# A change to a kernel

A Trainium2 kernel in raw Bass. Each change is traced through the code before it is run; then its result is given, and at the end why.

## The inputs

From the reference program:

~~~python
kernel_name = 'mk_conv_attn_hybrid_d4_conv_nhwc128_r4_1b296e'
~~~

The reference program's inputs, by name, type and shape:

~~~text
x: float32 [16, 56, 56, 32]
L0_conv_w_qkv: float32 [32, 384]
L0_conv_pos_emb: float32 [13, 13]
L0_conv_w_out: float32 [128, 32]
L0_conv_b_out: float32 [32]
L1_conv_router: float32 [64, 10, 32]
L1_conv_bo_time: float32 [32]
L1_conv_bo_send: float32 [32]
L1_conv_bo_recv: float32 [32]
L1_conv_g1: float32 [32]
L1_conv_be1: float32 [32]
L1_conv_g2: float32 [32]
L1_conv_be2: float32 [32]
L1_conv_g3: float32 [32]
L1_conv_be3: float32 [32]
L1_conv_g4: float32 [32]
L1_conv_be4: float32 [32]
L1_conv_W1a: float32 [32, 128]
L1_conv_b1a: float32 [128]
L1_conv_W2a: float32 [128, 32]
L1_conv_b2a: float32 [32]
L1_conv_W1b: float32 [32, 128]
L1_conv_b1b: float32 [128]
L1_conv_W2b: float32 [128, 32]
L1_conv_b2b: float32 [32]
L2_attn_W_Q: float32 [32, 32]
L2_attn_W_K: float32 [32, 32]
L2_attn_W_V: float32 [32, 32]
L2_ffn_gate_w: float32 [16, 32]
L2_ffn_gate_b: float32 [16]
L2_ffn_weight1: float32 [16, 33, 128]
L2_ffn_weight2: float32 [16, 129, 32]
L3_attn_Wq: float32 [32, 32]
L3_attn_Wk: float32 [32, 32]
L3_attn_Wv: float32 [32, 32]
L3_ffn_gate_w: float32 [16, 32]
L3_ffn_gate_b: float32 [16]
L3_ffn_weight1: float32 [16, 33, 128]
L3_ffn_weight2: float32 [16, 129, 32]
~~~

## The kernel

This version passes the check below. Parts that the changes do not touch are left out, as marked.

~~~python
from contextlib import ExitStack
import concourse.bass as bass
from concourse import mybir
from concourse.alu_op_type import AluOpType as ALU
class Shared:
    pass
F32, BF16, I32 = mybir.dt.float32, mybir.dt.bfloat16, mybir.dt.int32
ACT = mybir.ActivationFunctionType
AX = mybir.AxisListType
P = 128
C = 32
S = 56 * 56
NT = -(-S // P)
LAST = S - (NT - 1) * P
NEG = -1e30
def make_constants(nc, ctx):
    def sb(name, shape, dt):
        return ctx.enter_context(nc.sbuf_tensor(name, shape, dt))
    k = Shared()
    k.ident = sb("ident", [P, P], F32)
    k.ident_bf = sb("ident_bf", [P, P], BF16)
    k.mask_qk = sb("mask_qk", [P, P], BF16)
# ... lines 23 to 25 left out
    with nc.Block() as block:
        @block.gpsimd
        def _(pool):
            nc.gpsimd.memset(k.ident[:], 0.0).then_inc(made, 1)
            nc.gpsimd.memset(k.mask_qk[:], 0.0).then_inc(made, 1)
# ... lines 31 to 45 left out
            nc.gpsimd.tensor_copy(k.ident_bf[:], k.ident[:]).then_inc(made, 1)
# ... lines 47 to 50 left out
def token_stats(nc, m, eps, tag):
# ... lines 52 to 54 left out
    with ExitStack() as ctx:
# ... lines 56 to 66 left out
        with nc.Block() as block:
            @block.vector
            def _(dve):
                def sum_squares(g):
                    dve.wait_ge(squared, g + 1)
                    nc.vector.tensor_reduce(var[:, g * W:(g + 1) * W], sq[:, g % 2], AX.X,
                                            ALU.add).then_inc(var_summed, 1)
                for g in range(NG):
                    nc.vector.tensor_reduce(mean[g], tok[g], AX.X, ALU.add).then_inc(summed, 1)
# ... lines 76 to 80 left out
                    nc.vector.tensor_tensor(cent[:, g % 2], tok[g], mean[g][:, :, None].to_broadcast([P, W, C]),
# ... lines 82 to 88 left out
                nc.vector.reciprocal(m.rstd[:, 0:m.NB, :].rearrange("p b t -> p (b t)"), sd[:]).then_inc(pad_done, 1)
                nc.vector.memset(m.mean[:, m.NB, :], 0.0).then_inc(pad_done, 1)
                nc.vector.memset(m.rstd[:, m.NB, :], 1.0).then_inc(pad_done, 1)
# ... lines 92 to 97 left out
                        act.wait_ge(var_summed, g - 1)
                    nc.scalar.activation(sq[:, g % 2], cent[:, g % 2], ACT.Square).then_inc(squared, 1)
                act.wait_ge(var_scaled, 1)
                nc.scalar.activation(sd[:], var[:], ACT.Sqrt).then_inc(rooted, 1)
def causal_attention(nc, m, k, wq, wk, wv, tag):
    NB = m.NB
    QB = 512
    NJ = -(-S // QB)
    QT = QB // P
# ... lines 107 to 113 stand in the diff
        return QB if j < TAIL else LAST
    def q_tiles(j):
        return QT if j < TAIL else 1
    def score_banks(j):
        if j == TAIL:
            cuts = [LT * i // 5 for i in range(6)]
            return [[(u, 0, LAST, (u - a) * LAST) for u in range(a, b)] for a, b in zip(cuts, cuts[1:])] + \
                [[(LT, 0, LAST, 0)]]
        d = QT * j
        full = [[(u, 0, QB, 0)] for u in range(d)]
        diagonal = [[(d, 0, QB, 0)], [(d + 1, P, QB, 0)], [(d + 2, 2 * P, QB, 0), (d + 3, 3 * P, QB, 2 * P)]]
# ... lines 125 to 163 stand in the diff
    FINAL = {x: n for n, x in enumerate(y for y in WORK if y[0] == "final")}
    MASK = {n: i for i, n in enumerate(n for n in range(NS) if diagonal(n))}
    def shifts(img, j):
        return 32 * (img * NT + min(QT * (j + 1), NT))
    with ExitStack() as ctx:
        def sb(name, shape, dt=F32):
            return ctx.enter_context(nc.sbuf_tensor(f"{tag}_{name}", shape, dt))
        def pb(name, shape, dt=F32):
            return ctx.enter_context(nc.psum_tensor(f"{tag}_{name}", shape, dt))
        def sem(name):
            return ctx.enter_context(nc.semaphore(f"{tag}_{name}"))
        V = sb("v", [P, 2, NT, C])
        VR = sb("vr", [P, NT, QT, C])
        RES = sb("res", [P, NT, C])
# ... lines 178 to 197 stand in the diff
            def _(sp):
                sp.dma_start(WQ[:], wq).then_inc(w_in, 16)
                sp.dma_start(WK[:], wk).then_inc(w_in, 16)
                sp.dma_start(WV[:], wv).then_inc(w_in, 16)
            @block.tensor
            def _(pe):
                pe.wait_ge(w_in, 48)
                b = k.basis[:, 0:C]
                nc.tensor.matmul(ACC[0:C, 0:C], WQ[:], b, start=True, stop=True).then_inc(w_mm, 1)
# ... lines 207 to 213 stand in the diff
            def _(dve):
                nc.vector.memset(V[:, :, :, 0:1], 1.0)
# ... lines 216 to 232 stand in the diff
        item_full, item_copied, ot_ready = sem("item_full"), sem("item_copied"), sem("ot_ready")
        acc_read, rd_ready, t_added = sem("acc_read"), sem("rd_ready"), sem("t_added")
        with nc.Block() as block:
            @block.sync
            def _(sp):
                for img in range(NB):
                    for j in range(NJ):
                        nq, r = q_tiles(j), rows(QT * j)
                        sp.wait_ge(block_max, img * NJ + j + 1)
# ... lines 242 to 248 stand in the diff
            def _(pool):
                for x in WORK:
                    kind = x[0]
                    if kind == "res":
                        img = x[1]
                        if img:
                            pool.wait_ge(v_ready, img)
                        nc.gpsimd.tensor_tensor(
                            RES[:, :, 1:C], m.T[:, img, :, 1:C],
                            m.mean[:, img, :][:, :, None].to_broadcast([P, NT, C - 1]),
                            ALU.subtract).then_inc(res_ready, 1)
                    elif kind == "vr":
                        img = x[1]
                        pool.wait_ge(res_ready, img + 1)
                        if img:
                            pool.wait_ge(item_full, FILLED[("vT", img - 1, NJ - 1)] + 1)
                        nc.gpsimd.tensor_tensor(
                            VR[:, :, :, 1:C], RES[:, :, None, 1:C].to_broadcast([P, NT, QT, C - 1]),
                            m.rstd[:, img, :][:, :, None, None].to_broadcast([P, NT, QT, C - 1]),
                            ALU.mult).then_inc(vr_ready, 1)
                    elif kind == "v":
                        img = x[1]
                        if img > 1:
                            pool.wait_ge(pv_done, score_at(img - 1, 0))
                        nc.gpsimd.tensor_tensor(
                            V[:, img % 2, :, 1:C], RES[:, :, 1:C],
                            m.rstd[:, img, :][:, :, None].to_broadcast([P, NT, C - 1]),
                            ALU.mult).then_inc(v_ready, 1)
                    elif kind == "score" and x[1] in MASK:
                        n = x[1]
                        bank = SCORES[n][2]
                        r = rows(bank[0][0])
                        e = E[0:r, n % RE, 0:r]
                        pattern = [[1, r]]
                        if len(bank) == 2:
                            e = E[:, n % RE].rearrange("p (a b) -> p a b", b=2 * P)[:, :, 0:P]
# ... lines 285 to 288 left out
                    elif kind == "final":
                        _, img, j = x
                        nq, r = q_tiles(j), rows(QT * j)
                        t = m.T[0:r, img, QT * j:QT * j + nq, :]
                        pool.wait_ge(ot_ready, FINAL[x] + 1)
                        nc.gpsimd.tensor_tensor(t, t, OT[0:r, FINAL[x] % 2, 0:nq], ALU.add).then_inc(t_added, 1)
                pool.wait_ge(t_added, NB * NJ)
            @block.tensor
            def _(pe):
                def bank_free(x):
                    if PLACE[x] < RING:
                        return
# ... lines 301 to 307 stand in the diff
                    else:
                        pe.wait_ge(item_copied, COPIED[old] + 1)
                for x in WORK:
                    kind = x[0]
                    if kind == "score":
                        n = x[1]
                        img, j, bank = SCORES[n]
                        bank_free(x)
                        if n == score_at(img, j):
                            pe.wait_ge(shift_in, shifts(img, j))
                        g0 = C * (n % 2)
                        for u, c0, c1, o in bank:
                            r = rows(u)
                            last = nc.tensor.matmul(bank_of(x)[0:r, o:o + c1 - c0],
                                                    VT[g0:g0 + C, img % 2, u * P:u * P + r],
# ... lines 323 to 358 stand in the diff
                        bank_free(x)
                        if f == 0:
                            pe.wait_ge(vr_ready, img + 1)
# ... lines 362 to 390 stand in the diff
                        first = score_at(img, j)
                        pe.wait_ge(exp_done, n1)
                        masked = [n for n in range(n0, n1) if n in MASK]
                        if masked:
                            pe.wait_ge(mask_done, MASK[masked[-1]] + 1)
                        if n0 == first:
                            pe.wait_ge(v_ready, img + 1)
                            pe.wait_ge(acc_read, FINAL[("final", img, j)])
                        order = [u for bank in score_banks(j) for u, *_ in bank]
# ... lines 400 to 410 stand in the diff
                nc.scalar.preload_act_table(ACT.Exp)
                for x in WORK:
                    kind = x[0]
                    if kind == "score":
                        n = x[1]
                        bank = SCORES[n][2]
                        u, c0, c1, o = bank[-1]
                        r, w = rows(u), o + c1 - c0
                        act.wait_ge(s_full, n + 1)
                        if n >= RE:
                            act.wait_ge(pv_done, n - RE + 1)
                        nc.scalar.activation(E[0:r, n % RE, 0:w], bank_of(x)[0:r, 0:w], ACT.Exp).then_inc(exp_done, 1)
# ... lines 423 to 434 stand in the diff
                        dst = VT if kind == "vT" else QT_
                        act.wait_ge(item_full, FILLED[x] + 1)
                        nc.scalar.copy(dst[:, img % 2, f * QB:f * QB + w], bank_of(x)[:, 0:w]).then_inc(item_copied, 1)
            @block.vector
            def _(dve):
                for x in WORK:
                    if x[0] == "max":
                        n = x[1]
                        img, j, (part, d) = MAXES[n]
                        bank = bank_of(x)
                        mx = MX[:, (img + j) % 2]
# ... lines 446 to 477 stand in the diff
                        md = bank_of(x)[0:r, 0:nq * (C + 1)].rearrange("p (q c) -> p q c", c=C + 1)
                        rd = RD[0:r, FINAL[x] % 2, 0:nq, None]
                        if FINAL[x] >= 2:
                            dve.wait_ge(t_added, FINAL[x] - 1)
                        dve.wait_ge(item_full, FILLED[x] + 1)
                        nc.vector.reciprocal(rd, md[:, :, C:C + 1]).then_inc(rd_ready, 1)
                        dve.wait_ge(rd_ready, FINAL[x] + 1)
                        nc.vector.tensor_tensor(OT[0:r, FINAL[x] % 2, 0:nq], md[:, :, 0:C],
                                                rd.to_broadcast([r, nq, C]),
# ... lines 487 to 489 left out
def rsqrt_steps(nc, y, v, t, step):
    step(nc.vector.tensor_single_scalar(y.bitcast(I32), v.bitcast(I32), 1, ALU.logical_shift_right))
    step(nc.vector.tensor_scalar(y.bitcast(I32), y.bitcast(I32), -1.0, float(MAGIC), ALU.mult, ALU.add))
    for _ in range(3):
# ... lines 494 to 498 left out
def token_mlps(nc, m, k, w, eps, tag):
    QD = 4
    NQ = m.NB // QD
    PAIR = 2 if NQ % 2 == 0 else 1
    QB, TB = 512, 4
    NF = -(-NT // TB)
    W = NT * QD
    def rows(t):
        return P if t < NT - 1 else LAST
    def span(f):
        return QB * f, min(QB * (f + 1), S)
    with ExitStack() as ctx:
        def sb(name, shape, dt=F32):
            return ctx.enter_context(nc.sbuf_tensor(f"{tag}_{name}", shape, dt))
# ... lines 513 to 516 left out
        X = [sb(f"x{s}", [P, NT, QD, C]) for s in range(PAIR)]
# ... lines 518 to 520 left out
        RH, RT_RING, RU = 3, 2, 2
# ... lines 522 to 536 left out
        U = [pb(f"u{i}", [P, QB]) for i in range(RU)]
        OB = pb("ob", [P, QB])
        LOADS = 2 * (4 * QD + 3) + len(ROW)
        w_in, w_mm, w_step = sem("w_in"), sem("w_mm"), sem("w_step")
        with nc.Block() as block:
            @block.sync
            def _(sp):
# ... lines 544 to 555 left out
                for name, t in ROW.items():
                    sp.dma_start(t[:], w[name][None, :].to_broadcast([P, C])).then_inc(w_in, 16)
# ... lines 558 to 560 left out
            def _(pe):
                pe.wait_ge(w_in, 16 * LOADS)
                for i in range(2):
                    nc.tensor.matmul(U[i][:, 0:1], W1[i][0:C, :], BC[i][:], start=True, stop=True).then_inc(w_mm, 1)
            @block.vector
            def _(dve):
# ... lines 567 to 572 left out
                dve.wait_ge(w_mm, 2)
# ... lines 574 to 598 left out
        MLPS = [(s, i) for i in range(2) for s in range(PAIR)]
        NM_ = len(MLPS)
        N = NF * QD
        VS = NL * (4 + RSQRT_STEPS)
        with nc.Fori(0, NQ // PAIR) as o:
            with nc.Block() as block:
                @block.gpsimd
                def _(pool):
# ... lines 607 to 617 left out
                    for n, (s, which) in enumerate(LNS):
                        pool.wait_ge(centred, o * NL + n + 1)
                        nc.gpsimd.tensor_tensor(SQ[s][:], X[s][:], X[s][:], ALU.mult).then_inc(squared, 1)
                        if which in (2, 4):
# ... lines 622 to 637 left out
                            else:
                                nc.gpsimd.tensor_tensor(X[s][:], X[s][:], row[1], ALU.add).then_inc(affine, 1)
# ... lines 640 to 643 left out
                def _(dve):
# ... lines 645 to 649 left out
                    for n, (s, which) in enumerate(LNS):
# ... lines 651 to 657 left out
                        else:
                            mlp = MLPS.index((s, which // 2 - 1))
                            dve.wait_ge(u_read, (o * NM_ + mlp + 1) * NF)
# ... lines 661 to 673 left out
                def _(pe):
                    for q, (s, i) in enumerate(MLPS):
# ... lines 676 to 678 left out
                        def flip(f):
                            if t0 + f >= RT_RING:
                                pe.wait_ge(tr_read, o * (NM_ * NF) + t0 + f - RT_RING + 1)
# ... lines 682 to 688 left out
                        def second(f):
                            lo, hi = span(f)
                            bank = U[(t0 + f) % RU]
                            if t0 + f >= RU:
                                pe.wait_ge(z_done, o * (NM_ * NF) + t0 + f - RU + 1)
                            nc.tensor.matmul(bank[:, 0:hi - lo], DG[i][:], XT[s][:, lo:hi], start=True, stop=False)
                            pe.wait_ge(gelu_done, o * (NM_ * N) + n0 + QD * f + QD)
# ... lines 696 to 700 left out
                        def flip_back(f):
                            pe.wait_ge(z_done, o * (NM_ * NF) + t0 + f + 1)
                            if t0 + f >= 1:
                                pe.wait_ge(u_read, o * (NM_ * NF) + t0 + f)
                            pe.nop(nofuse=True)
                            for t in range(TB * f, min(TB * f + TB, NT)):
                                c0, r = (t % TB) * P, rows(t)
# ... lines 708 to 711 left out
                        for n in range(N):
                            f, b = n // QD, n % QD
                            lo, hi = span(f)
                            if b == 0:
                                if f + 1 < NF:
                                    flip(f + 1)
                                pe.wait_ge(tr_read, o * (NM_ * NF) + t0 + f + 1)
                            if n0 + n >= RH:
                                pe.wait_ge(gelu_done, o * (NM_ * N) + n0 + n - RH + 1)
# ... lines 721 to 729 left out
                def _(act):
                    nc.scalar.preload_act_table(ACT.Gelu)
                    for q, (s, i) in enumerate(MLPS):
                        t0, n0 = q * NF, q * N
                        def take_flip(f):
                            lo, hi = span(f)
                            act.wait_ge(tr_full, o * (NM_ * NF) + t0 + f + 1)
                            nc.scalar.copy(XT[s][:, lo:hi], TR[(t0 + f) % RT_RING][:, 0:hi - lo]).then_inc(tr_read, 1)
                        def take_z(f):
                            lo, hi = span(f)
                            act.wait_ge(u_full, o * (NM_ * NF) + t0 + f + 1)
                            nc.scalar.activation(Z[(t0 + f) % 2][:, 0:hi - lo], U[(t0 + f) % RU][:, 0:hi - lo],
                                                 ACT.Identity, bias=BB[i][:]).then_inc(z_done, 1)
                        def take_out(f):
                            act.wait_ge(ob_full, o * (NM_ * NF) + t0 + f + 1)
# ... lines 745 to 750 left out
                        for n in range(N):
# ... lines 752 to 755 left out
                            act.wait_ge(h_full, o * (NM_ * N) + n0 + n + 1)
                            if b == 0 and t0 + f >= 2:
                                act.wait_ge(u_full, o * (NM_ * NF) + t0 + f - 1)
# ... lines 759 to 770 left out
K = WS * WS
SLOT = 64
HEADS = 4
def window_attention(nc, m, k, wqkvT, pos, w_out, b_out, eps, tag, load=None):
    NB = m.NB
    HK = HEADS * K
# ... lines 777 to 783 left out
    def rows(t):
        return P if t < NT - 1 else LAST
    with ExitStack() as ctx:
        def sb(name, shape, dt=F32):
            return ctx.enter_context(nc.sbuf_tensor(f"{tag}_{name}", shape, dt))
# ... lines 789 to 819 left out
        w_in, w_mm, w_st, w_pl = sem("w_in"), sem("w_mm"), sem("w_st"), sem("w_pl")
        with nc.Block() as block:
            @block.sync
            def _(sp):
                for i, t in enumerate((WQT, WKT, WVT)):
                    sp.dma_start(t[:], wqkvT[i * P:(i + 1) * P, :].rearrange("(h d) c -> d h c", d=C)).then_inc(w_in, 16)
                sp.dma_start(WO[:], w_out.rearrange("(h d) c -> d h c", d=C)).then_inc(w_in, 16)
# ... lines 827 to 860 left out
            def _(pe):
                pe.wait_ge(w_in, 16 * (5 + K))
                for h in range(HEADS):
# ... lines 864 to 866 left out
                    nc.tensor.matmul(YP[0:C, o], WVT[:, h], WO[:, h], start=True, stop=True).then_inc(w_mm, 1)
                pe.wait_ge(w_pl, 17)
                for i in range(2):
                    nc.tensor.matmul(MXB[i][0:K, 0:K], U4[:, 2 * i, :], U4[:, 2 * i + 1, :],
                                     start=True, stop=True).then_inc(w_mm, 1)
                pe.wait_ge(w_st, 10)
                for i in range(4):
                    nc.tensor.transpose(SL[0][0:K, i * K:(i + 1) * K], MSK[BIAS:BIAS + K, i, :],
                                        k.ident[BIAS:BIAS + K, BIAS:BIAS + K]).then_inc(w_mm, 1)
            @block.vector
            def _(dve):
# ... lines 878 to 883 left out
                dve.wait_ge(w_mm, HEADS)
# ... lines 885 to 890 left out
                dve.wait_ge(w_mm, HEADS + 2)
# ... lines 892 to 896 left out
                dve.wait_ge(w_mm, HEADS + 6)
# ... lines 898 to 938 left out
        with nc.Block() as block:
            @block.tensor
            def _(pe):
                def flip(img, base, f, at):
                    pe.wait_ge(yp_read, base + at + 1)
                    if f == 0:
                        pe.wait_ge(xc_ready, img + 1)
                    for t in range(4 * f, min(4 * f + 4, NT)):
                        c0 = (t % 4) * P
# ... lines 948 to 958 left out
                def pairs(banks, par, i, buf, slot):
                    for p in range(NW // 2):
                        bank = banks[p // 2]
                        c0 = (p % 2) * HK
# ... lines 963 to 980 left out
                def weigh(g, par, i, at):
# ... lines 982 to 985 left out
                    for pp in range(NW // 4):
                        c0 = pp * K
                        for h in range(HEADS):
                            for o in range(2):
                                p, o0 = 2 * pp + o, o * SLOT
# ... lines 991 to 1002 left out
                with pe.Fori(0, NB // 2) as pair_of:
                    for par in range(2):
# ... lines 1005 to 1009 left out
                        for i in range(NW):
# ... lines 1011 to 1032 left out
                            if i == NW - 1:
                                weigh(g, par, i, dp_at[("pv", i)])
                                for f in range(NBK):
                                    pe.wait_ge(dp_read, dp_base(g) + dp_at[("back", f)] + 1)
                                    for t in range(16 * f, min(16 * f + 16, NT)):
                                        c0, r = (t % 16) * C, rows(t)
# ... lines 1039 to 1275 left out
def expert_choice(nc, m, k, gate_wT, gate_b, weight1, weight2, tag):
    QD = 4
# ... lines 1278 to 1280 left out
    QB = 512
    CH = -(-S // QB)
    TB = QB // P
    NB4 = -(-NT // TB)
    def rows(t):
        return P if t < NT - 1 else LAST
    def span(f):
        return QB * f, min(QB * (f + 1), S)
    with ExitStack() as ctx:
        def sb(name, shape, dt=F32):
            return ctx.enter_context(nc.sbuf_tensor(f"{tag}_{name}", shape, dt))
# ... lines 1292 to 1305 left out
        SAME = sb("same", [P, QD, C])
        M8 = sb("m8", [P, TOPK])
        NM = sb("nm", [P, 1])
        SUM = sb("sum", [P, 1])
# ... lines 1310 to 1318 left out
        RING = 4
        R = [pb(f"r{i}", [P, QB]) for i in range(RING)]
# ... lines 1321 to 1323 left out
        with nc.Block() as block:
# ... lines 1325 to 1330 left out
            def _(pool):
# ... lines 1332 to 1335 left out
                for h in range(NH):
                    part = SAME[h * 64:(h + 1) * 64]
# ... lines 1338 to 1360 left out
        N_A = len(FILLS)
# ... lines 1362 to 1365 left out
        with nc.Fori(0, NO) as o:
            with nc.Block() as block:
                @block.tensor
                def _(pe):
# ... lines 1370 to 1376 left out
                    for n, (x, h, f) in enumerate(FILLS):
                        free(n)
                        pe.nop(nofuse=True)
                        bank = R[n % RING]
                        lo, hi = span(f)
                        if x == "xT":
                            if f == 0:
                                pe.wait_ge(norm_step, o * NH * 2 + 2 * h + 2)
                            for t in range(TB * f, min(TB * f + TB, NT)):
                                c0, r = (t % TB) * P, rows(t)
# ... lines 1387 to 1394 left out
                        elif x == "wT":
# ... lines 1396 to 1398 left out
                            for t in range(TB * f, min(TB * f + TB, NT)):
                                c0, r = (t % TB) * P, rows(t)
                                last = nc.tensor.transpose(bank[0:r, c0:c0 + P], EX[:, t * P:t * P + r], k.ident[:])
                        else:
# ... lines 1403 to 1429 left out
                            for t in range(TB * f, min(TB * f + TB, NT)):
                                c0, r = (t % TB) * P, rows(t)
# ... lines 1432 to 1437 left out
                def _(act):
                    for n in range(N_A):
                        x, h, f = FILLS[n]
                        bank = R[n % RING]
# ... lines 1442 to 1463 left out
                def _(dve):
# ... lines 1465 to 1507 left out
                    for i in range(N_V):
                        x, h, f = FILLS[N_A + i]
                        bank = R[(N_A + i) % RING]
# ... lines 1511 to 1517 left out
NB = 16
# ... lines 1519 to 1542 left out
def program(nc, a, out):
    with ExitStack() as ctx:
        k = make_constants(nc, ctx)
        m = Shared()
        m.NB = NB
        m.sem = lambda name: ctx.enter_context(nc.semaphore(name))
# ... lines 1549 to 1587 left out
~~~

## The check

Each version is built for the chip and then run in the instruction-level simulator with its race detector on. The run must end, and the outputs must be finite and agree with the reference within bounds. A version can fail by a data race, a semaphore race, a deadlock, NaN or inf, wrong values, a read of memory that it has not written, or a refusal by the build. The simulator fills memory that was never written with NaN and refuses most reads of bytes that still belong to an earlier tile. The race detector takes semaphore waits and drains, with what follows from them, as order. Queue order serves between TensorE's matmuls and transposes, except in the row-tile case below; on another engine it does not order a compute instruction's write after an earlier compute instruction's read, whatever the distance. It also counts as data races, when nothing orders them, two engines on one PSUM bank and 32-partition quadrant, reads included; two matmuls from different row tiles of one tiling mode into one bank and quadrant; and two Pool instructions in which different Q7 cores both read or both write the same 16 partitions, the cores being counted from each operand's start partition. A wait on an engine's compute instruction covers its earlier compute instructions. Most reads of SBUF or PSUM bytes last written under another tensor's name are refused, padding included.

## Change 1, to the kernel above

~~~diff
--- before.py
+++ after.py
@@ -107,7 +107,7 @@
     TAIL = NJ - 1
     LT = NT - 1
     RING, RE = 7, 21
-    LEAD, LAG, BATCH = 28, 6, 8
+    LEAD, LAG, BATCH = 28, 6, 12
     def rows(t):
         return P if t < LT else LAST
     def width(j):
@@ -125,39 +125,59 @@
         return full[:QT] + diagonal + full[QT:]
     def max_banks(j):
         if j == TAIL:
-            return [("tail", c) for c in range(TAIL)] + [("corner", 0)]
-        return [("near", d) for d in range(3)] + [("far", n) for n in range(QT * j)]
+            return [("tail", c) for c in range(TAIL)]
+        return [("near", d) for d in range(2)] + [("far", n) for n in range(QT * j)]
     SCORES = [(img, j, x) for img in range(NB) for j in range(NJ) for x in score_banks(j)]
-    MAXES = [(img, j, x) for img in range(NB) for j in range(NJ) for x in max_banks(j)]
-    NS, NM = len(SCORES), len(MAXES)
-    PER = NS // NB
+    PER = len(SCORES) // NB
     def score_at(img, j):
         return img * PER + sum(len(score_banks(i)) for i in range(j))
     def max_at(img, j):
-        return img * (NM // NB) + sum(len(max_banks(i)) for i in range(j))
+        return img * (NM // NB) + sum(len(max_banks(i)) + 1 for i in range(j))
     def diagonal(n):
         img, j, bank = SCORES[n]
         return bank[-1][0] >= QT * j
-    RANK = {"max": 0, "score": 1, "pv": 2, "acc": 3, "final": 4, "vT": 5, "q": 6, "res": 7, "vr": 8, "v": 9}
-    timed = [(n, ("score", n)) for n in range(NS)]
-    timed += [(n * NS / NM - LEAD, ("max", n)) for n in range(NM)]
+    BATCHES = []
     for img in range(NB):
         for j in range(NJ):
             a, b = score_at(img, j), score_at(img, j + 1)
             parts = -(-(b - a) // BATCH)
             cuts = [a + (b - a) * i // parts for i in range(parts + 1)]
-            timed += [(y - 1 + LAG, ("pv", img, j, x, y)) for x, y in zip(cuts, cuts[1:])]
-            timed += [(b - 1 + LAG, ("acc", img, j)), (b - 1 + LAG + 4, ("final", img, j))]
+            BATCHES += [(y - 1 + LAG, img, j, x, y) for x, y in zip(cuts, cuts[1:])]
+    NS, NM = len(SCORES), NB * sum(len(max_banks(j)) + 1 for j in range(NJ))
+    MAXES, MASK_AT = [], {}
+    def max_time(n):
+        return n * NS / NM - LEAD
+    for img in range(NB):
+        for j in range(NJ):
+            banks = max_banks(j)
+            spots = [(len(MAXES) + i, x[0]) for i in range(len(banks) + 1) for x in BATCHES
+                     if x[0] // 2 == max_time(len(MAXES) + i) // 2 - 1]
+            spot, at = spots[0] if spots else (len(MAXES), max_time(len(MAXES)) - 2)
+            MASK_AT[spot] = at
+            banks.insert(spot - len(MAXES), ("edge", 0))
+            MAXES += [(img, j, x) for x in banks]
+    RANK = {"max": 0, "score": 1, "q": 2, "pv": 3, "acc": 4, "final": 5, "vT": 6, "mask": 7, "res": 8, "vr": 9, "v": 10}
+    timed = [(n, ("score", n)) for n in range(NS)]
+    timed += [(max_time(n), ("max", n)) for n in range(NM)]
+    timed += [(at, ("mask", n)) for n, at in MASK_AT.items()]
+    timed += [(at, ("pv", *x)) for at, *x in BATCHES]
+    for img in range(NB):
+        for j in range(NJ):
+            b = score_at(img, j + 1)
+            later = [at for at, i, jj, x, y in BATCHES if x == b]
+            timed += [(b - 1 + LAG, ("acc", img, j)), (later[0] if later else b + LAG + 3, ("final", img, j))]
         for f in range(NJ):
             at = (img - 1) * PER + (6, 16, 26, 38, 52, 66, 80)[f]
             if img == 0:
-                at = min(max_at(0, f) * NS / NM - LEAD - 8, 2 * f - 20)
+                at = min(max_time(max_at(0, f)) - 8, 2 * f - 20)
+            else:
+                at = min((x[0] for x in BATCHES), key=lambda t: abs(t - at))
             timed += [(at, ("vT", img, f)), (at + 4, ("q", img, f))]
         vr = (img - 2) * PER + 82 if img > 1 else (img - 1) * PER + 1 if img else -LEAD - 20
         v = (img - 1) * PER + 14 if img > 1 else vr
         timed += [(vr, ("res", img)), (vr, ("vr", img)), (v, ("v", img))]
     WORK = [x for at, x in sorted(timed, key=lambda y: (y[0] // 2, RANK[y[1][0]], y[0]))]
-    BANKED = [x for x in WORK if x[0] in ("max", "score", "vT", "q", "final")]
+    BANKED = [x for x in WORK if x[0] in ("mask", "score", "vT", "q", "final") or x[0] == "max" and x[1] not in MASK_AT]
     PLACE = {x: n for n, x in enumerate(BANKED)}
     COPIED = {x: n for n, x in enumerate(y for y in WORK if y[0] in ("vT", "q"))}
     FILLED = {x: n for n, x in enumerate(y for y in WORK if y[0] in ("vT", "q", "final"))}
@@ -178,20 +198,20 @@
         VT = sb("vT", [P, 2, S])
         QT_ = sb("qT", [P, 2, S])
         E = sb("e", [P, RE, QB])
-        MX = sb("mx", [P, 2, QT, 10])
+        MX = sb("mx", [P, 2, QT, 8])
         MT = sb("mt", [P, 8])
         NM_ = sb("nm", [P, 2, NJ, QT])
         O = sb("o", [P, 2, QB])
         RD = sb("rd", [P, 2, QT])
         OT = sb("ot", [P, 2, QT, C])
-        A = sb("A", [C, QT, C])
+        A = sb("A", [P, QT, C])
         WF = sb("wf", [P, C + 1])
         WQ, WK, WV = sb("wq", [C, C]), sb("wk", [C, C]), sb("wv", [C, C])
-        WQB, WKB = sb("wqb", [C, C]), sb("wkb", [C, C])
+        WQB, WKB = sb("wqb", [C, QT, C]), sb("wkb", [C, C])
         R = [pb(f"r{i}", [P, QB]) for i in range(RING)]
         ACC = pb("acc", [P, QB])
         def bank_of(x):
-            return R[PLACE[x] % RING]
+            return R[PLACE[("mask", x[1]) if x[0] == "max" and x[1] in MASK_AT else x] % RING]
         w_in, w_mm, w_out = sem("w_in"), sem("w_mm"), sem("w_out")
         with nc.Block() as block:
             @block.sync
@@ -207,7 +227,8 @@
                 pe.wait_ge(w_out, 1)
                 nc.tensor.matmul(ACC[0:C, 0:C], WK[:], b, start=True, stop=True).then_inc(w_mm, 1)
                 pe.wait_ge(w_out, 2)
-                nc.tensor.matmul(ACC[0:C, 0:C], WQB[:], WKB[:], start=True, stop=True).then_inc(w_mm, 1)
+                nc.tensor.matmul(ACC[:, 0:C], WQB[:].rearrange("p r c -> p (r c)"), WKB[:],
+                                 start=True, stop=True).then_inc(w_mm, 1)
                 pe.wait_ge(w_out, 3)
                 nc.tensor.matmul(ACC[:, 0:C], k.basis[:], WV[:], start=True, stop=True).then_inc(w_mm, 1)
             @block.vector
@@ -216,17 +237,18 @@
                 nc.vector.memset(VR[:, :, :, 0:1], 1.0)
                 nc.vector.memset(MX[:], -3.0e38)
                 dve.wait_ge(w_mm, 1)
-                nc.vector.tensor_copy(WQB[:], ACC[0:C, 0:C]).then_inc(w_out, 1)
+                nc.vector.tensor_copy(WQB[:], ACC[0:C, None, 0:C].to_broadcast([C, QT, C])).then_inc(w_out, 1)
                 dve.wait_ge(w_mm, 2)
                 nc.vector.tensor_copy(WKB[:], ACC[0:C, 0:C]).then_inc(w_out, 1)
                 dve.wait_ge(w_mm, 3)
-                nc.vector.tensor_scalar(A[:], ACC[0:C, None, 0:C].to_broadcast([C, QT, C]), float(C) ** -0.5, None,
+                nc.vector.tensor_scalar(A[:], ACC[:, None, 0:C].to_broadcast([P, QT, C]), float(C) ** -0.5, None,
                                         ALU.mult).then_inc(w_out, 1)
                 dve.wait_ge(w_mm, 4)
                 nc.vector.tensor_copy(WF[:, 0:C], ACC[:, 0:C]).then_inc(w_out, 1)
                 for g in range(4):
                     nc.vector.tensor_copy(WF[g * C:(g + 1) * C, C:C + 1], k.ident[0:C, 0:1]).then_inc(w_out, 1)
                 dve.wait_ge(w_out, 8)
+                nc.vector.memset(ACC[:], 0.0)
         res_ready, vr_ready, v_ready = sem("res_ready"), sem("vr_ready"), sem("v_ready")
         s_full, exp_done, mask_done, pv_done = sem("s_full"), sem("exp_done"), sem("mask_done"), sem("pv_done")
         m_full, max_read, block_max, shift_in = sem("m_full"), sem("max_read"), sem("block_max"), sem("shift_in")
@@ -242,7 +264,7 @@
                         for i in range(nq):
                             c = j * QB + i * P
                             for g0 in (0, C):
-                                sp.dma_start(QT_[g0:g0 + 1, img % 2, c:c + r], NM_[0:r, img % 2, j, i:i + 1],
+                                sp.dma_start(QT_[g0:g0 + 1, img % 2, c:c + r], NM_[P - r:P, img % 2, j, i:i + 1],
                                              allow_slow_non_contiguous=True).then_inc(shift_in, 16)
                         sp.wait_ge(shift_in, shifts(img, j))
             @block.gpsimd
@@ -301,7 +323,7 @@
                     old = BANKED[PLACE[x] - RING]
                     if old[0] == "score":
                         pe.wait_ge(exp_done, old[1] + 1)
-                    elif old[0] == "max":
+                    elif old[0] in ("max", "mask"):
                         pe.wait_ge(max_read, old[1] + 1)
                     elif old[0] == "final":
                         pe.wait_ge(ot_ready, FINAL[old] + 1)
@@ -323,36 +345,38 @@
                                                     QT_[g0:g0 + C, img % 2, j * QB + c0:j * QB + c1],
                                                     start=True, stop=True)
                         last.then_inc(s_full, 1)
+                    elif kind == "mask":
+                        _, j, _ = MAXES[x[1]]
+                        bank_free(x)
+                        mask = k.mask_qk[:][:, None, :].to_broadcast([P, QT, P]) if j < TAIL else k.mask_qk[:, P - LAST:P]
+                        nc.tensor.matmul(bank_of(x)[:, 0:width(j)], k.ident_bf[:], mask, start=True, stop=False)
                     elif kind == "max":
                         n = x[1]
                         img, j, (part, d) = MAXES[n]
-                        bank_free(x)
+                        if n not in MASK_AT:
+                            bank_free(x)
                         if n == max_at(img, j):
                             pe.wait_ge(item_copied, COPIED[("q", img, j)] + 1)
                         g0 = C * (2 + n % 2)
-                        def dots(o, t, c0, c1, start, stop=True):
-                            r = rows(t)
-                            return nc.tensor.matmul(bank_of(x)[0:r, o:o + c1 - c0],
-                                                    QT_[g0:g0 + C, img % 2, t * P:t * P + r],
+                        def dots(o, q0, c0, c1, start=True, stop=True):
+                            return nc.tensor.matmul(bank_of(x)[:, o:o + c1 - c0], QT_[g0:g0 + C, img % 2, q0:q0 + P],
                                                     VT[g0:g0 + C, img % 2, c0:c1], start=start, stop=stop)
-                        if part == "near":
+                        q0 = j * QB if j < TAIL else S - P
+                        if part == "edge" and j < TAIL:
+                            for i in range(QT):
+                                last = dots(i * P, q0 + i * P, q0 + i * P, q0 + (i + 1) * P, False, i == QT - 1)
+                        elif part == "edge":
+                            last = dots(0, q0, LT * P, S, False)
+                        elif part == "near":
                             if d == 0:
-                                nc.tensor.matmul(bank_of(x)[:], k.ident_bf[:],
-                                                 k.mask_qk[:][:, None, :].to_broadcast([P, QT, P]),
-                                                 start=True, stop=False)
-                            for i in range(d, QT):
-                                t = QT * j + i
-                                last = dots((i - d) * P, t, (t - d) * P, (t - d) * P + P, d > 0, d > 0 or i == QT - 1)
-                            if d == 2:
-                                last = dots(2 * P, t, (t - 3) * P, (t - 2) * P, True)
+                                dots(0, q0 + P, q0, q0 + P)
+                                last = dots(P, q0 + 3 * P, q0, q0 + 3 * P)
+                            else:
+                                last = dots(0, q0 + 2 * P, q0, q0 + 2 * P)
                         elif part == "far":
-                            last = dots(0, QT * j + d // j, d % j * QB, d % j * QB + QB, True)
-                        elif part == "tail":
-                            last = dots(0, LT, d * QB, d * QB + QB, True)
+                            last = dots(0, q0 + d // j * P, d % j * QB, d % j * QB + QB)
                         else:
-                            nc.tensor.matmul(bank_of(x)[0:LAST, 0:LAST], k.ident_bf[0:LAST, 0:LAST],
-                                             k.mask_qk[0:LAST, 0:LAST], start=True, stop=False)
-                            last = dots(0, LT, LT * P, S, False)
+                            last = dots(0, q0, d * QB, d * QB + QB)
                         last.then_inc(m_full, 1)
                     elif kind == "vT":
                         _, img, f = x
@@ -362,29 +386,31 @@
                         for i in range(q_tiles(f)):
                             t = QT * f + i
                             r = rows(t)
-                            last = nc.tensor.matmul(bank_of(x)[:, i * P:i * P + r],
-                                                    VR[0:r, t].rearrange("p a c -> p (a c)"),
-                                                    k.ident[0:r, 0:r], start=True, stop=True)
+                            last = nc.tensor.transpose(bank_of(x)[:, i * P:i * P + r],
+                                                       VR[0:r, t].rearrange("p a c -> p (a c)"), k.ident[0:r, 0:r])
                         last.then_inc(item_full, 1)
                     elif kind == "q":
                         _, img, f = x
                         w = width(f)
                         bank_free(x)
                         pe.wait_ge(item_copied, COPIED[("vT", img, f)] + 1)
-                        nc.tensor.matmul(bank_of(x)[:, 0:w], A[:].rearrange("p r c -> p (r c)"),
-                                         VT[0:C, img % 2, f * QB:f * QB + w],
-                                         start=True, stop=True).then_inc(item_full, 1)
+                        for i in range(q_tiles(f)):
+                            g0, o, r = i * C, i * P, min(w, P)
+                            last = nc.tensor.matmul(bank_of(x)[:, o:o + r], A[g0:g0 + C].rearrange("p r c -> p (r c)"),
+                                                    VT[g0:g0 + C, img % 2, f * QB + o:f * QB + o + r],
+                                                    start=True, stop=True)
+                        last.then_inc(item_full, 1)
                     elif kind == "final":
                         _, img, j = x
-                        n = P if j else C
                         bank_free(x)
                         pe.wait_ge(acc_read, FINAL[x] + 1)
                         for i in range(q_tiles(j)):
                             r = rows(QT * j + i)
                             o = i * (C + 1)
+                            g = slice(0, P) if j else slice(i * C, i * C + C)
                             last = nc.tensor.matmul(bank_of(x)[0:r, o:o + C + 1],
-                                                    O[0:n, FINAL[x] % 2, i * P:i * P + r],
-                                                    WF[0:n, :], start=True, stop=True)
+                                                    O[g, FINAL[x] % 2, i * P:i * P + r],
+                                                    WF[g, :], start=True, stop=True)
                         last.then_inc(item_full, 1)
                     elif kind == "pv":
                         _, img, j, n0, n1 = x
@@ -400,11 +426,14 @@
                         for n in range(n0, n1):
                             for u, c0, c1, o in SCORES[n][2]:
                                 r = rows(u)
-                                cg = C * (u % 4) if j else 0
-                                same = [y for y in order if y % 4 == u % 4] if j else order
-                                last = nc.tensor.matmul(ACC[cg:cg + C, c0:c1], V[0:r, img % 2, u, :],
-                                                        E[0:r, n % RE, o:o + c1 - c0],
-                                                        start=u == same[0], stop=u == same[-1])
+                                same = [y for y in order if y % 4 == u % 4]
+                                cuts = [(C * (u % 4), c0, c1, u == same[0], u == same[-1])]
+                                if j == 0:
+                                    cuts = [(C * i, i * P, (i + 1) * P, u == 0, u == i) for i in range(u, QT)]
+                                for cg, a, b, start, stop in cuts:
+                                    last = nc.tensor.matmul(ACC[cg:cg + C, a:b], V[0:r, img % 2, u, :],
+                                                            E[0:r, n % RE, o + a - c0:o + b - c0],
+                                                            start=start, stop=stop)
                             last.then_inc(pv_done, 1)
             @block.scalar
             def _(act):
@@ -423,12 +452,12 @@
                     elif kind == "acc":
                         _, img, j = x
                         final = ("final", img, j)
-                        w, r = width(j), P if j else C
+                        w = width(j)
                         act.wait_ge(pv_done, score_at(img, j + 1))
                         if FINAL[final] >= 2:
                             before = next(y for y in FINAL if FINAL[y] == FINAL[final] - 2)
                             act.wait_ge(item_full, FILLED[before] + 1)
-                        nc.scalar.copy(O[0:r, FINAL[final] % 2, 0:w], ACC[0:r, 0:w]).then_inc(acc_read, 1)
+                        nc.scalar.copy(O[:, FINAL[final] % 2, 0:w], ACC[:, 0:w]).then_inc(acc_read, 1)
                     elif kind in ("vT", "q"):
                         _, img, f = x
                         w = width(f)
@@ -446,32 +475,32 @@
                         if n == max_at(img, j):
                             dve.wait_ge(block_max, img * NJ + j)
                         dve.wait_ge(m_full, n + 1)
-                        if part == "near":
-                            w = QT - d
-                            last = nc.vector.tensor_reduce(mx[:, d:QT, d],
-                                                           bank[:, 0:w * P].rearrange("p (a b) -> p a b", a=w),
-                                                           AX.X, ALU.max)
-                            if d == 2:
-                                last = nc.vector.tensor_reduce(mx[:, 3, 3:4], bank[:, 2 * P:3 * P], AX.X, ALU.max)
+                        def largest(to, frm):
+                            return nc.vector.tensor_reduce(to, frm, AX.X, ALU.max)
+                        if part == "edge" and j < TAIL:
+                            last = largest(mx[:, :, 0], bank[:].rearrange("p (a b) -> p a b", a=QT))
+                        elif part == "edge":
+                            last = largest(MT[P - LAST:P, TAIL:TAIL + 1], bank[P - LAST:P, 0:LAST])
+                        elif part == "near" and d == 0:
+                            largest(mx[:, 1, 1:2], bank[:, 0:P])
+                            last = largest(mx[:, 3, 1:2], bank[:, P:QB])
+                        elif part == "near":
+                            last = largest(mx[:, 2, 1:2], bank[:, 0:2 * P])
                         elif part == "far":
-                            last = nc.vector.tensor_reduce(mx[:, d // j, QT + d % j:QT + d % j + 1], bank[:], AX.X,
-                                                           ALU.max)
-                        elif part == "tail":
-                            last = nc.vector.tensor_reduce(MT[0:LAST, d:d + 1], bank[0:LAST, :], AX.X, ALU.max)
+                            last = largest(mx[:, d // j, 2 + d % j:3 + d % j], bank[:])
                         else:
-                            last = nc.vector.tensor_reduce(MT[0:LAST, TAIL:TAIL + 1], bank[0:LAST, 0:LAST], AX.X,
-                                                           ALU.max)
+                            last = largest(MT[P - LAST:P, d:d + 1], bank[P - LAST:P, :])
                         last.then_inc(max_read, 1)
                         if n == max_at(img, j + 1) - 1:
                             dve.wait_ge(max_read, n + 1)
                             if img >= 2:
                                 dve.wait_ge(shift_in, shifts(img - 2, j))
                             if j < TAIL:
-                                nc.vector.tensor_reduce(NM_[:, img % 2, j], mx[:, :, 0:QT + j], AX.X, ALU.max,
+                                nc.vector.tensor_reduce(NM_[:, img % 2, j], mx[:, :, 0:2 + j], AX.X, ALU.max,
                                                         negate=True).then_inc(block_max, 1)
                             else:
-                                nc.vector.tensor_reduce(NM_[0:LAST, img % 2, j, 0:1], MT[0:LAST, 0:TAIL + 1], AX.X,
-                                                        ALU.max, negate=True).then_inc(block_max, 1)
+                                nc.vector.tensor_reduce(NM_[P - LAST:P, img % 2, j, 0:1], MT[P - LAST:P, 0:TAIL + 1],
+                                                        AX.X, ALU.max, negate=True).then_inc(block_max, 1)
                     elif x[0] == "final":
                         _, img, j = x
                         nq, r = q_tiles(j), rows(QT * j)
~~~

### Trace

1. Hunks in order.
 - `BATCH` goes from 8 to 12.
 - Schedule: `BATCHES`, `MASK_AT`, a new "mask" work item, an "edge" max item, new ranks; `BANKED` holds masks and omits the edges.
 - Tiles: `MX` has 8 columns, `A` is `[P, QT, C]`, `WQB` is `[C, QT, C]`; `bank_of` sends an edge to its mask's bank.
 - Setup: `WQB` is replicated, the third weight matmul writes 128 partitions, and `ACC` gets a memset.
 - SP: the shift DMA reads `NM_[P - r:P]`.
 - PE: mask and dots rewritten; vT becomes a transpose; q becomes one matmul per tile from `A[g0:g0 + C]`; final at j = 0 uses `O[g]`, `WF[g]`; pv at j = 0 spreads over column groups.
 - ACT copies all of `ACC`. DVE's max reductions are rewritten.

2. Constants. S = 3136, NT = 25, LAST = 64, NJ = 7, TAIL = 6, QT = 4. Scores per image: 4j + 3 for j = 0..5 gives 78, and the tail gives 6, so PER = 84. Maxes per image: 1 + 2 + 4j gives 78, and the tail gives 7, so 85. `max_at` adds one per block for the edge, which agrees with `NM`.

3. Can `BATCH` 12 starve the ring of 21 E slots? A batch ending at y is placed at y + 5, so scores up to about y + 6 come first. Score y + 6 waits `pv_done` for y + 6 - 20 = y - 14, which lies before the batch start y - 12. No cycle.

4. Can a mask's bank be wanted again before its edge is issued? A mask sits in the two-unit bucket before its edge, ranked after that bucket's scores, q, final and vT. The next bucket starts with its maxes, rank 0. So the edge follows after a couple of banked items, fewer than RING = 7. The release wait `pe.wait_ge(max_read, old[1] + 1)` therefore concerns an edge already issued. The fallback time, `max_time - 2`, gives the same spacing.

5. Mask and edge numerics. The mask matmul starts with `start=True, stop=False`; the edge dots use `start=False` in that same bank, all four with one `g0`. The mask has K = 128 and the dots K = 32, so they are not two row tiles of one mode. For the tail, `mask_qk[:, 64:128]` is 64 wide with query rows S - 128..S - 1; only partitions 64..127 are reduced, into `MT[64:128]`. The DMA then reads `NM_[64:128]`, which is what was written. Columns: edge 0, near 1, far 2..j + 1, read as `0:2 + j`, at most 7 of 8. Row 0 of column 1 keeps the -3.0e38 memset. Values agree.

6. The `ACC` memset has no increment. Is PE's first pv write ordered after it? It follows `dve.wait_ge(w_out, 8)`, which covers the DVE reads of `ACC`. Later PE waits `shift_in`, SP issued that after `block_max`, and `block_max` comes from a later DVE instruction; a wait on it covers earlier ones. Ordered.

7. pv at j = 0. For u = 0 the cuts are groups i = 0..3, writing `ACC[32i:32i + 32, 128i:128i + 128]`, with `start` true. For u = 1, i = 1..3 and `start` is false; for u = 3, only i = 3. Each group is its own quadrant, so each start clears only its own bits. All use `V[0:128]`, K = 128, so there is one row tile and different column tiles. E offsets `o + a - c0` are 0..384 at u = 0, and 256 at u = 3. Correct.

8. q. Trip f = 0, img = 0: `q_tiles(0)` = 4, w = 512. The loop issues:
 - i = 0: `A[0:32]`, `VT[0:32, 0, 0:128]` to `bank[:, 0:128]`;
 - i = 1: `A[32:64]`, `VT[32:64, 0, 128:256]` to `bank[:, 128:256]`;
 - i = 2: partitions 64..95 to `bank[:, 256:384]`;
 - i = 3: partitions 96..127 to `bank[:, 384:512]`.
 The output has 128 partitions, so every one of these writes touches all four quadrants of the one bank.

9. Does anything separate those four? The waits, `bank_free(x)` and `item_copied`, stand before the loop; only `last.then_inc(item_full, 1)` follows it. The contraction rows start at 0, 32, 64 and 96, which are four row tiles of one K = 32 mode. The Trainium skill's PSUM page says different row tiles cannot access one bank at the same time, and that two TensorE writes from different row tiles of one mode into one bank and quadrant raise the collision. Queue order does not serve across row tiles. The disjoint columns are no defence, since the conflict is by bank and quadrant.

10. Was this present before? The removed line used `VT[0:C, ...]` in one matmul, a single row tile. Scores alternate `g0` between 0 and 32, and maxes between 64 and 96, but two such items use one bank only with a `bank_free` wait between them. So the conflict is new.

11. Final at j = 0 repeats it: `O[32i:32i + 32]` with `WF[32i:32i + 32]` writes `bank[0:128, 33i:33i + 33]` for i = 0..3, again four row tiles in one bank without a wait. For j > 0, K = 128 and there is one row tile. At the tail, q has one trip and is clean.

12. Build rules. fp32 transpose from `VR[0:r]` to an fp32 bank with an r by r identity is an accepted form. `A` at partition 96 with K = 32 matches the starts that the max dots already use. `WQB` flattened gives 128 stationary columns. No operand is refused by a stated rule.

13. Weighing. The q conflict is met on the very first block's q, on every schedule, because nothing stands between its four matmuls; final at j = 0 comes later with the same fault. No deadlock, unwritten read or wrong mask turned up. The forecast is a data race on a PSUM bank between row tiles.

Verdict before the run: it fails with a data race (chance of passing: 4 in 100).

### Result

The version failed with a data race.

~~~text
PsumBankConflict: PSUM bank conflict (core 0): PE WRITE(L2a_r2) and the earlier PE WRITE(L2a_r2) both use PSUM bank 2, partitions 0-31, and nothing orders them: the earlier instruction is PE instruction #7289 and engine PE is only synchronized with PE instructions through #7284. PSUM collision: two Tensor Engine matmuls from different row tiles (stationary operands at SBUF partitions 0 and 32, tiling mode 32x128) write the same PSUM bank quadrant (partitions 0-127 and 0-127) without ordering. The PE array runs different row tiles of one tiling mode concurrently; on trn2 this is NRT error 1004 (PSUM_COLLISION) at 4 or more fp32 columns per matmul and silently wrong sums at 1-2 columns.
Prior Instruction I-8609 :  PE Matmult wait:S[L2a_item_copied]>=1 out=[dt.float32@L2a_r2_set:[[512, 128], [1, 128]]] in=[dt.float32@L2a_vT_set:[[6272, 32], [1, 128]], dt.float32@L2a_A_set:[[128, 32], [1, 128]]] start_tensor_calc=True stop_tensor_calc=True tile_size=(32, 128) tile_position=(0, 0) 
Current Instruction I-8610 :  PE Matmult out=[dt.float32@L2a_r2_set+128:[[512, 128], [1, 128]]] in=[dt.float32@L2a_vT_set+200832:[[6272, 32], [1, 128]], dt.float32@L2a_A_set+4096:[[128, 32], [1, 128]]] start_tensor_calc=True stop_tensor_calc=True tile_size=(32, 128) tile_position=(32, 0) 
~~~

## Trying a fix

Steps 8 and 9 found this, and step 11 its twin. Instructions I-8609 and I-8610 are the q trips i = 0 and 1, at `tile_position` (0, 0) and (32, 0), both into `L2a_r2`. The fix gives each q bank one row tile, and puts waits between final's four tiles at j = 0.

~~~diff
--- before.py
+++ after.py
@@ -255,4 +255,5 @@
         item_full, item_copied, ot_ready = sem("item_full"), sem("item_copied"), sem("ot_ready")
         acc_read, rd_ready, t_added = sem("acc_read"), sem("rd_ready"), sem("t_added")
+        final_mm = sem("final_mm")
         with nc.Block() as block:
             @block.sync
@@ -395,10 +396,8 @@
                         bank_free(x)
                         pe.wait_ge(item_copied, COPIED[("vT", img, f)] + 1)
-                        for i in range(q_tiles(f)):
-                            g0, o, r = i * C, i * P, min(w, P)
-                            last = nc.tensor.matmul(bank_of(x)[:, o:o + r], A[g0:g0 + C].rearrange("p r c -> p (r c)"),
-                                                    VT[g0:g0 + C, img % 2, f * QB + o:f * QB + o + r],
-                                                    start=True, stop=True)
-                        last.then_inc(item_full, 1)
+                        g0 = C * (f % 4)
+                        nc.tensor.matmul(bank_of(x)[:, 0:w], A[g0:g0 + C].rearrange("p r c -> p (r c)"),
+                                         VT[g0:g0 + C, img % 2, f * QB:f * QB + w],
+                                         start=True, stop=True).then_inc(item_full, 1)
                     elif kind == "final":
                         _, img, j = x
@@ -409,7 +408,11 @@
                             o = i * (C + 1)
                             g = slice(0, P) if j else slice(i * C, i * C + C)
+                            if j == 0 and i > 0:
+                                pe.wait_ge(final_mm, img * (QT - 1) + i)
                             last = nc.tensor.matmul(bank_of(x)[0:r, o:o + C + 1],
                                                     O[g, FINAL[x] % 2, i * P:i * P + r],
                                                     WF[g, :], start=True, stop=True)
+                            if j == 0 and i < QT - 1:
+                                last.then_inc(final_mm, 1)
                         last.then_inc(item_full, 1)
                     elif kind == "pv":
~~~

One q matmul per bank leaves no second row tile there, and `A` and `VT` hold equal copies in all four groups. At j = 0, final trip i waits for 3 * img + i increments, exactly those issued before it, so the chain orders its row tiles without a deadlock. `item_full` still rises once per item. The risks are one more semaphore and a later fault in the new mask schedule or the `ACC` handling that the early stop hid. Chance of passing: 83 in 100.

The patched version passed the check.

The run confirms that the patched version, which was not run on a chip, passes with one row tile per q bank and the `final_mm` waits at j = 0. The patch cures the fault. It gives up q's split into four matmuls within a block, and any overlap of the four finals at j = 0. One row tile per q bank is a choice, not a need: waits between the four q matmuls would also have ordered them. No run tested the final waits alone. No other printed place needs mending.

## Why change 1 failed

The deciding rule is in the Trainium skill's PSUM page and in the check: different row tiles of one tiling mode may not write one bank and quadrant unordered, and queue order does not serve between them. Before the change, q was one matmul from `VT[0:C, ...]`, and final at j = 0 read `O[0:n, ...]` with n = C, so each bank had one row tile.

A chip would be harmed: the page measures error 1004 at 4 or more fp32 columns, and each of the conflicting q matmuls writes 128 here.

The trace in hindsight. Steps 8 and 9 decided it, and they hold. The message confirms the first q, as step 13 forecast.

The second fault, in step 11 (final at j = 0), was never reported on its own, because the checker stopped earlier. The code shows it, and the patched version orders those matmuls.

The patched version keeps the mask and edge schedule, `BATCH` of 12, the pv column groups and the `ACC` memset. Its pass settles for the checker the points closed in steps 3, 4, 5, 6 and 7.

To carry over. When matmuls come from different row tiles of one tiling mode, for instance after one matmul is split by 32-partition rows, check that their outputs do not share a PSUM bank and quadrant, or that a wait orders them; disjoint columns and TensorE queue order do not separate row tiles.
